# A change to a kernel

A Trainium2 kernel in Tile for eight cores. Each change is traced through the code before it is run; then its result is given, and at the end why.

## The inputs

From the reference program:

~~~python
kernel_name = 'mk_adaln_ffn_d1_seqx_r4_e3c43f'
~~~

The reference program's inputs, by name, type and shape, before any split over the cores:

~~~text
x: bfloat16 [16, 256, 512]
cond_2048: bfloat16 [16, 512]
L0_cond_W_emb: bfloat16 [512, 1024]
L0_cond_b_emb: bfloat16 [1024]
L0_cond_g_norm: bfloat16 [512]
L0_cond_W_qkv: bfloat16 [512, 1536]
L0_cond_g_q: bfloat16 [32]
L0_cond_g_k: bfloat16 [32]
L0_cond_W_out: bfloat16 [512, 512]
L0_ffn_w_fc: bfloat16 [2048, 512]
L0_ffn_w_proj: bfloat16 [512, 2048]
~~~

## The kernel

This version passes the check below.

~~~python
import ml_dtypes
import numpy as np
from concourse import mybir
import concourse.bass as bass
from concourse.libnrt import ArmIdentity
from concourse.kernels.custom_comms.operand import get_peer_info
BF = mybir.dt.bfloat16
F32 = mybir.dt.float32
ALU = mybir.AluOpType
ACT = mybir.ActivationFunctionType
AX = mybir.AxisListType
ALL8 = ("core_a", "core_b", "hbm")
GROUPS = [list(range(8))]
EPS = 1e-6
CLIP = (128.0 - 1e-6) / 128.0
def input_shard_spec():
    return {
        "x": (ALL8, None, None),
        "cond_2048": (ALL8, None),
        "L0_ffn_w_fc": (ALL8, None),
        "L0_ffn_w_proj": (None, ALL8),
    }
def kernel(tc, ins, outs):
    nc = tc.nc
    x_d, cond_d = ins["x"], ins["cond_2048"]
    wemb_d, bemb_d, gn_d = ins["L0_cond_W_emb"], ins["L0_cond_b_emb"], ins["L0_cond_g_norm"]
    wqkv_d, gq_d, gk_d, wout_d = ins["L0_cond_W_qkv"], ins["L0_cond_g_q"], ins["L0_cond_g_k"], ins["L0_cond_W_out"]
    wfc_d, wproj_d = ins["L0_ffn_w_fc"], ins["L0_ffn_w_proj"]
    out_d = outs[0]
    const_np = np.zeros((128, 288), np.float32)
    const_np[:, 0:128] = np.eye(128)
    for p in range(128):
        const_np[p, 128 + p // 32] = 1.0 / 32
        for u in range(4):
            const_np[32 * u + p // 32, 160 + p] = 1.0
    const_d = nc.inline_tensor(const_np.astype(ml_dtypes.bfloat16), name="consts")
    def follow(later, earlier):
        tc.add_manual_dep(later.ins, earlier.ins.name, mybir.DependencyInfo(mybir.DependencyClass.NoSync, mybir.DependencyReason.DATA), reason="issue order")
    with tc.sbuf_pool(name="sb", bufs=1) as sb, tc.sbuf_pool(name="wk", bufs=2) as wk, tc.sbuf_pool(name="w1", bufs=1) as w1, tc.psum_pool(name="ps", bufs=2) as ps:
        with tc.manual_schedule(engines={mybir.EngineType.PE}):
            nc.scalar.preload_act_table_set("natural_log_exp_and_others")
            small = sb.tile([20, 128], BF, name="small")
            gsm = sb.tile([2, 128], BF, name="gsm")
            consts = sb.tile([128, 288], BF, name="consts_sb")
            xt = sb.tile([128, 4, 512], BF, name="xt")
            wemb = sb.tile([128, 4, 1024], BF, name="wemb", tag="early")
            wqkv = sb.tile([128, 4, 1536], BF, name="wqkv")
            wfp = sb.tile([128, 2, 1024], BF, name="wfp")
            wout = sb.tile([128, 4, 512], BF, name="wout")
            wemb_v = wemb_d[:, :].rearrange("(c p) n -> p c n", p=128)
            wqkv_v = wqkv_d[:, :].rearrange("(c p) n -> p c n", p=128)
            x_v = x_d[:, :, :].rearrange("b (t p) d -> p b t d", p=128)
            nc.scalar.dma_start(out=small[0:8, :], in_=cond_d[:, :].rearrange("b (c p) -> (b c) p", p=128))
            nc.scalar.dma_start(out=small[8:16, :], in_=bemb_d[:].rearrange("(c p) -> c p", p=128))
            nc.scalar.dma_start(out=small[16:20, :], in_=gn_d[:].rearrange("(c p) -> c p", p=128))
            nc.sync.dma_start(out=xt[:, 0:2, :], in_=x_v[:, 0])
            nc.sync.dma_start(out=consts[:, 0:128], in_=const_d[:, 0:128])
            nc.sync.dma_start(out=xt[:, 2:4, :], in_=x_v[:, 1])
            nc.sync.dma_start(out=wemb[:, 0:2, :], in_=wemb_v[:, 0:2, :])
            nc.sync.dma_start(out=wemb[:, 2:4, :], in_=wemb_v[:, 2:4, :])
            nc.sync.dma_start(out=gsm[0:1, :].rearrange("o (r d) -> o r d", r=4), in_=gq_d[:].unsqueeze(0).unsqueeze(0).broadcast_to((1, 4, 32)))
            nc.sync.dma_start(out=gsm[1:2, :].rearrange("o (r d) -> o r d", r=4), in_=gk_d[:].unsqueeze(0).unsqueeze(0).broadcast_to((1, 4, 32)))
            nc.sync.dma_start(out=wqkv[:, :, 0:256], in_=wqkv_v[:, :, 0:256])
            nc.sync.dma_start(out=wqkv[:, :, 512:768], in_=wqkv_v[:, :, 512:768])
            nc.sync.dma_start(out=consts[:, 128:288], in_=const_d[:, 128:288])
            nc.sync.dma_start(out=wfp[:, 0, :].rearrange("p (a b) -> p a b", a=2), in_=wfc_d[:, :].rearrange("(a p) d -> p a d", p=128))
            nc.sync.dma_start(out=wfp[:, 1, :].rearrange("p (a b) -> p a b", a=4), in_=wproj_d[:, :].rearrange("(a p) d -> p a d", p=128))
            for col, n in ((1024, 512), (256, 256), (768, 256)):
                nc.sync.dma_start(out=wqkv[:, :, col:col + n], in_=wqkv_v[:, :, col:col + n])
            nc.sync.dma_start(out=wout[:], in_=wout_d[:, :].rearrange("(c p) n -> p c n", p=128))
            ident = consts[:, 0:128]
            blk = consts[:, 128:160]
            sel = consts[:, 160:288]
            ones = sb.tile([128, 512], BF, name="ones")
            nc.vector.memset(ones[:], 1.0)
            onesf = sb.tile([128, 128], F32, name="onesf")
            nc.vector.memset(onesf[:], 1.0)
            epst = sb.tile([128, 1], F32, name="epst")
            nc.vector.memset(epst[:], EPS)
            halfn = sb.tile([128, 4], F32, name="halfn")
            nc.gpsimd.memset(halfn[:], -0.5)
            p_warm = ps.tile([128, 1024], F32, name="p_warm", tag="big")
            def warm(n, src):
                for _ in range(n):
                    nc.tensor.matmul(p_warm[:, 0:256], ones[:, 0:128], src[:, 0:256], start=True, stop=True)
            ssq = sb.tile([128, 4], F32, name="ssq")
            rx = sb.tile([128, 4], F32, name="rx")
            xs = sb.tile([128, 4, 512], BF, name="xs")
            for b in range(2):
                for t in (2 * b, 2 * b + 1):
                    junk = w1.tile([128, 512], BF, name="junk", tag="junk")
                    nc.scalar.activation(junk[:], xt[:, t, :], ACT.Square, accum_out=ssq[:, t:t + 1])
                bs = slice(2 * b, 2 * b + 2)
                nc.scalar.activation(rx[:, bs], ssq[:, bs], ACT.Ln, bias=epst[:], scale=1.0 / 512)
                nc.scalar.activation(rx[:, bs], rx[:, bs], ACT.Exp, scale=-0.5)
                for t in (2 * b, 2 * b + 1):
                    nc.vector.tensor_scalar(xs[:, t, :], xt[:, t, :], rx[:, t:t + 1], None, ALU.mult)
            warm(24, ones)
            p_small = ps.tile([128, 20], BF, name="p_small", tag="sm")
            nc.tensor.transpose(p_small[:], small[0:20, :], ident[0:20, 0:20])
            smT = sb.tile([128, 20], F32, name="smT")
            nc.vector.tensor_copy(smT[:], p_small[:])
            condT = sb.tile([128, 8], BF, name="condT")
            nc.vector.tensor_copy(condT[:], p_small[:, 0:8])
            xm = sb.tile([128, 4, 512], BF, name="xm")
            p_xs = []
            for b in range(2):
                p_x = ps.tile([128, 4, 256], BF, name="p_x", tag="mid")
                for c in range(4):
                    for t in range(2):
                        nc.tensor.transpose(p_x[:, c, t * 128:(t + 1) * 128], xs[:, 2 * b + t, c * 128:(c + 1) * 128], ident)
                p_xs.append(p_x)
            p_ss = ps.tile([128, 8, 2], F32, name="p_ss", tag="sm")
            for j in range(8):
                for c in range(4):
                    nc.tensor.matmul(p_ss[:, j, :], wemb[:, c, j * 128:(j + 1) * 128], condT[:].rearrange("p (b c) -> p c b", b=2)[:, c, :], start=(c == 0), stop=(c == 3))
            ss = sb.tile([128, 8, 2], F32, name="ss")
            nc.vector.tensor_tensor(ss[:], p_ss[:], smT[:, 8:16].unsqueeze(2).broadcast_to((128, 8, 2)), ALU.add)
            aa = sb.tile([128, 4, 2], F32, name="aa")
            nc.vector.scalar_tensor_tensor(aa[:], ss[:, 0:4, :], 1.0, smT[:, 16:20].unsqueeze(2).broadcast_to((128, 4, 2)), ALU.add, ALU.mult)
            warm(14, xs[:, 3, :])
            for b in range(2):
                bt = slice(b * 256, (b + 1) * 256)
                for c in range(4):
                    if c % 2 == 0 or (b, c) == (1, 3):
                        last_v = nc.vector.tensor_scalar(xm[:, c, bt], p_xs[b][:, c, :], aa[:, c, b:b + 1], ss[:, 4 + c, b:b + 1], ALU.mult, ALU.add)
                    else:
                        last_a = nc.scalar.activation(xm[:, c, bt], p_xs[b][:, c, :], ACT.Identity, scale=aa[:, c, b:b + 1], bias=ss[:, 4 + c, b:b + 1])
            p_g = ps.tile([128, 2], BF, name="p_g", tag="sm")
            nc.tensor.transpose(p_g[:], gsm[:], ident[0:2, 0:2])
            gT = sb.tile([128, 2], F32, name="gT")
            nc.vector.tensor_copy(gT[:], p_g[:])
            gqk = sb.tile([128, 1], F32, name="gqk")
            nc.vector.tensor_tensor(gqk[:], gT[:, 0:1], gT[:, 1:2], ALU.mult)
            asum = sb.tile([128, 2], F32, name="asum")
            allsum = sb.tile([1, 8, 2], F32, name="allsum")
            gam = sb.tile([128, 2], F32, name="gam")
            thr = sb.tile([128, 2], F32, name="thr")
            nthr = sb.tile([128, 2], F32, name="nthr")
            wT = sb.tile([128, 2, 1024], BF, name="wT")
            wall = sb.tile([128, 8, 2048], BF, name="wall")
            def w_sum():
                junkw = w1.tile([128, 1024], BF, name="junkw", tag="junk")
                follow(nc.vector.tensor_reduce(asum[:, 0:1], wfp[:, 0, :], AX.X, ALU.add, apply_absolute_value=True), last_v)
                follow(nc.scalar.activation(junkw[:], wfp[:, 1, :], ACT.Abs, accum_out=asum[:, 1:2]), last_a)
                p_as = ps.tile([128, 2], F32, name="p_as", tag="sm")
                nc.tensor.matmul(p_as[:], onesf[:], asum[:], start=True, stop=True)
                mysum = sb.tile([1, 2], F32, name="mysum")
                nc.vector.tensor_copy(mysum[:], p_as[0:1, :])
                with tc.collective(replica_groups=GROUPS, shared_outs=[allsum[:]], sems=1) as cc:
                    (recv,) = cc.sems
                    inc = cc.remote_dma_broadcast_einops(allsum[:], mysum[:], remote_sem=recv, repeat="R p f -> S p R f")
                    cc.wait_inc(recv, inc, acquire=[allsum[:]])
            def w_thr():
                p_gm = ps.tile([128, 8, 2], F32, name="p_gm", tag="sm")
                nc.tensor.matmul(p_gm[:].rearrange("p a b -> p (a b)"), onesf[0:1, :], allsum[:].rearrange("p a b -> p (a b)"), start=True, stop=True)
                gsum = sb.tile([128, 2], F32, name="gsum")
                nc.vector.tensor_reduce(gsum[:], p_gm[:].rearrange("p a b -> p b a"), AX.X, ALU.add)
                nc.vector.tensor_scalar(gam[:], gsum[:], 1.0 / (2048 * 512), None, ALU.mult)
                nc.vector.tensor_scalar(thr[:], gam[:], EPS, 0.5, ALU.add, ALU.mult)
                nc.vector.tensor_scalar(nthr[:], thr[:], -1.0, None, ALU.mult)
            def w_ternary(i):
                eng = nc.vector if i == 0 else nc.gpsimd
                neg = wk.tile([128, 1024], BF, name="neg", tag="hc")
                eng.tensor_scalar(neg[:], wfp[:, i, :], nthr[:, i:i + 1], None, ALU.is_lt)
                pos = wk.tile([128, 1024], BF, name="pos", tag="hh")
                eng.tensor_scalar(pos[:], wfp[:, i, :], thr[:, i:i + 1], None, ALU.is_gt)
                wtn = wk.tile([128, 1024], BF, name="wtn", tag="hT")
                eng.tensor_tensor(wtn[:], pos[:], neg[:], ALU.subtract)
                return wtn
            def w_trans(i, wtn):
                p_w = ps.tile([128, 1024], BF, name="p_w", tag="mid")
                if i == 0:
                    for c in range(4):
                        for a in range(2):
                            nc.tensor.transpose(p_w[:, c * 256 + a * 128:c * 256 + (a + 1) * 128], wtn[:, a * 512 + c * 128:a * 512 + (c + 1) * 128], ident)
                    nc.vector.tensor_copy(wT[:, i, :], p_w[:])
                else:
                    for c in range(2):
                        for a in range(4):
                            nc.tensor.transpose(p_w[:, c * 512 + a * 128:c * 512 + (a + 1) * 128], wtn[:, a * 256 + c * 128:a * 256 + (c + 1) * 128], ident)
                    nc.vector.tensor_copy(wT[:, i, :], p_w[:])
            def w_send():
                with tc.collective(replica_groups=GROUPS, shared_outs=[wall[:]], sems=1) as cc:
                    (recv,) = cc.sems
                    inc = cc.remote_dma_broadcast_einops(wall[:], wT[:].rearrange("p a b -> p (a b)"), remote_sem=recv, repeat="R p f -> S p R f")
                    cc.wait_inc(recv, inc, acquire=[wall[:]])
            qT = sb.tile([128, 4, 512], BF, name="qT")
            kT = sb.tile([128, 4, 512], BF, name="kT")
            vt = sb.tile([128, 4, 512], BF, name="vt")
            oT = sb.tile([128, 4, 512], BF, name="oT")
            def emit_v(t):
                p_v = ps.tile([128, 512], F32, name="p_v", tag="mid")
                for c in range(4):
                    nc.tensor.matmul(p_v[:], xm[:, c, t * 128:(t + 1) * 128], wqkv[:, c, 1024:1536], start=(c == 0), stop=(c == 3))
                if t < 2:
                    nc.scalar.copy(vt[:, t, :], p_v[:])
                else:
                    nc.vector.tensor_copy(vt[:, t, :], p_v[:])
            raws, rss = {}, {}
            def qk_a(g, parts=(0, 1)):
                if 0 in parts:
                    raws[g] = sb.tile([128, 2, 512], BF, name=f"raw{g}"), wk.tile([128, 2, 512], BF, name="sq")
                rw, sq = raws[g]
                if g < 2:
                    p_q = ps.tile([128, 2, 512], F32, name="p_q", tag="big")
                    outs_ = [p_q[:, i, :] for i in range(2)]
                else:
                    outs_ = {i: ps.tile([128, 512], F32, name="p_q1", tag="mid")[:] for i in parts}
                for i in parts:
                    col = i * 512 + g * 128
                    for c in range(4):
                        nc.tensor.matmul(outs_[i], wqkv[:, c, col:col + 128], xm[:, c, :], start=(c == 0), stop=(c == 3))
                if g < 2:
                    if g == 0:
                        nc.scalar.copy(rw[:], p_q[:])
                    else:
                        nc.vector.tensor_copy(rw[:], p_q[:])
                    nc.vector.tensor_tensor(sq[:], rw[:], rw[:], ALU.mult)
                else:
                    for i in parts:
                        if g == 2:
                            nc.scalar.copy(rw[:, i, :], outs_[i])
                        else:
                            nc.vector.tensor_copy(rw[:, i, :], outs_[i])
                        nc.vector.tensor_tensor(sq[:, i, :], rw[:, i, :], rw[:, i, :], ALU.mult)
            def qk_m(gs):
                n = 64 * len(gs)
                p_ms = ps.tile([128, 512], F32, name="p_ms", tag="sm")
                for u in range(2 * len(gs)):
                    nc.tensor.matmul(p_ms[32 * u:32 * u + 32, :], blk, raws[gs[u // 2]][1][:, u % 2, :], start=True, stop=True, tile_position=(0, 32 * u))
                lnm = wk.tile([128, 512], F32, name="lnm", tag="h")
                nc.scalar.activation(lnm[0:n, :], p_ms[0:n, :], ACT.Ln, bias=epst[0:n, :])
                rs = wk.tile([128, 512], BF, name="rs")
                nc.scalar.activation(rs[0:n, :], lnm[0:n, :], ACT.Exp, scale=-0.5)
                for k, g in enumerate(gs):
                    rss[g] = rs, 2 * k
            def qk_b(g):
                rs, u0 = rss[g]
                pbs = [ps.tile([128, 512], F32, name="p_b", tag="mid") for i in range(2)]
                for i in range(2):
                    r = slice(32 * (u0 + i), 32 * (u0 + i) + 32)
                    nc.tensor.matmul(pbs[i][:], sel[r, :], rs[r, :], start=True, stop=True, tile_position=(32 * (u0 + i), 0))
                nc.vector.tensor_tensor(qT[:, g, :], raws[g][0][:, 0, :], pbs[0][:], ALU.mult)
                nc.vector.scalar_tensor_tensor(kT[:, g, :], raws[g][0][:, 1, :], gqk[:], pbs[1][:], ALU.mult, ALU.mult)
            live = {}
            def L(b, g):
                pts = []
                for hp in range(2):
                    p_l = ps.tile([128, 2, 2, 256], F32, name="p_l", tag="big")
                    for j2 in range(2):
                        j = hp * 2 + j2
                        r = slice(32 * j, 32 * j + 32)
                        for kt in range(2):
                            k0 = b * 256 + kt * 128
                            nc.tensor.matmul(p_l[:, j2, kt, :], kT[r, g, k0:k0 + 128], qT[r, g, b * 256:(b + 1) * 256], start=True, stop=True, tile_position=(32 * j, 0))
                    pt = wk.tile([128, 2, 2, 256], BF, name=f"pt{hp}")
                    exp_ops.append(nc.scalar.activation(pt[:], p_l[:], ACT.Exp, scale=32.0 ** -0.5))
                    pts.append(pt)
                live[b, g] = pts
            exp_ops = []
            def P(b, g):
                pts = live.pop((b, g))
                p_o = ps.tile([128, 2, 256], F32, name="p_o", tag="sm")
                for z in range(2):
                    for kt in range(2):
                        for j in range(4):
                            r = slice(32 * j, 32 * j + 32)
                            h = 4 * g + j
                            w = vt[:, 2 * b + kt, h * 32:(h + 1) * 32] if z == 0 else ones[:, 0:32]
                            nc.tensor.matmul(p_o[r, z, :], w, pts[j // 2][:, j % 2, kt, :], start=(kt == 0), stop=(kt == 1), tile_position=(0, 32 * j))
                rec = wk.tile([128, 256], F32, name="rec")
                if (b, g) in ((0, 0), (0, 1), (1, 0)):
                    nc.vector.reciprocal(rec[:], p_o[:, 1, :])
                else:
                    lns = wk.tile([128, 256], F32, name="lns")
                    nc.scalar.activation(lns[:], p_o[:, 1, :], ACT.Ln)
                    exp_ops.append(nc.scalar.activation(rec[:], lns[:], ACT.Exp, scale=-1.0))
                nc.vector.tensor_tensor(oT[:, g, b * 256:(b + 1) * 256], rec[:], p_o[:, 0, :], ALU.mult)
            xhT = sb.tile([128, 4, 512], BF, name="xhT")
            mv1 = sb.tile([128, 4, 2], F32, name="mv1")
            r1 = sb.tile([128, 4], F32, name="r1")
            s1 = sb.tile([128, 4], F32, name="s1")
            xhs = {}
            def absmax(ga):
                nc.vector.tensor_scalar(ga[:, 1:2], ga[:, 3:4], -1.0, ga[:, 2:3], ALU.mult, ALU.max)
                nc.vector.tensor_scalar(ga[:, 0:1], ga[:, 1:2], CLIP, None, ALU.mult)
                nc.vector.tensor_scalar(ga[:, 1:2], ga[:, 1:2], -CLIP, None, ALU.mult)
            def emit_y(t):
                p_y = ps.tile([128, 512], F32, name="p_y", tag="mid")
                for c in range(4):
                    nc.tensor.matmul(p_y[:], oT[:, c, t * 128:(t + 1) * 128], wout[:, c, :], start=(c == 0), stop=False)
                for c in range(4):
                    nc.tensor.matmul(p_y[:, c * 128:(c + 1) * 128], oT[:, c, t * 128:(t + 1) * 128], ident, start=False, stop=(c == 3))
                st = wk.tile([128, 6], F32, name="st")
                nc.vector.bn_stats(st[:], p_y[:])
                nc.vector.bn_aggr(mv1[:, t, :], st[:])
                xc = wk.tile([128, 512], BF, name="xc")
                ga = wk.tile([128, 4], F32, name="ga")
                nc.vector.tensor_scalar(xc[:], p_y[:], mv1[:, t, 0:1], -1e30, ALU.subtract, ALU.max, accum_out=ga[:, 2:3])
                junkm = w1.tile([128, 512], BF, name="junkm", tag="junkm")
                nc.vector.tensor_scalar(junkm[:], xc[:], 1.0, 1e30, ALU.mult, ALU.min, accum_out=ga[:, 3:4])
                absmax(ga)
                xh = wk.tile([128, 512], BF, name="xh")
                nc.vector.tensor_scalar(xh[:], xc[:], ga[:, 0:1], ga[:, 1:2], ALU.min, ALU.max)
                xhs[t] = xh
            def y_trans(t):
                p_t = ps.tile([128, 4, 128], BF, name="p_t", tag="mid")
                for c in range(4):
                    nc.tensor.transpose(p_t[:, c, :], xhs[t][:, c * 128:(c + 1) * 128], ident)
                nc.vector.tensor_copy(xhT[:, :, t * 128:(t + 1) * 128], p_t[:])
                nc.vector.tensor_scalar(r1[:, t:t + 1], mv1[:, t, 1:2], EPS, None, ALU.add)
                nc.gpsimd.tensor_tensor(r1[:, t:t + 1], r1[:, t:t + 1], halfn[:, t:t + 1], ALU.pow)
                nc.vector.tensor_scalar(s1[:, t:t + 1], r1[:, t:t + 1], gam[:, 0:1], None, ALU.mult)
            wfcv = wall[:, :, 0:1024].rearrange("p r (c o) -> p r c o", c=4)
            wprv = wall[:, :, 1024:2048].rearrange("p r (c o) -> p r c o", c=2)
            gat = [sb.tile([128, 8, 512], BF, name=f"gat{t}", tag="early" if t == 3 else f"gat{t}") for t in range(4)]
            res = sb.tile([128, 4, 512], BF, name="res")
            out_v = out_d[:, :, :].rearrange("(r b) (t p) d -> p b t r d", b=2, p=128)
            hst, hhs, hTs, pfs = {}, {}, {}, {}
            def fc(t, half):
                if half == 0:
                    hst[t] = wk.tile([128, 2, 1024], BF, name="h"), wk.tile([128, 2], F32, name="hs")
                h, hs = hst[t]
                p_h = ps.tile([128, 2, 512], F32, name="p_h", tag="big")
                for q in range(2):
                    r = (half * 2 + q) * 2
                    for c in range(4):
                        nc.tensor.matmul(p_h[:, q, :].rearrange("p (a b) -> p a b", a=2), xhT[:, c, t * 128:(t + 1) * 128], wfcv[:, r:r + 2, c, :], start=(c == 0), stop=(c == 3))
                gl = nc.scalar.activation(h[:, half, :], p_h[:].rearrange("p a b -> p (a b)"), ACT.Gelu, scale=s1[:, t:t + 1], accum_out=hs[:, half:half + 1])
                for e in exp_ops[-2:]:
                    follow(gl, e)
                if half == 0:
                    return
                m2 = wk.tile([128, 1], F32, name="m2")
                nc.vector.tensor_scalar(m2[:], hs[:, 0:1], hs[:, 1:2], 1.0 / 2048, ALU.add, ALU.mult)
                hc = wk.tile([128, 2048], BF, name="hc")
                ga = wk.tile([128, 4], F32, name="ga2")
                nc.vector.tensor_scalar(hc[:], h[:].rearrange("p a b -> p (a b)"), m2[:], -1e30, ALU.subtract, ALU.max, accum_out=ga[:, 2:3])
                junkm = w1.tile([128, 2048], BF, name="junkm2", tag="junkm")
                nc.vector.tensor_scalar(junkm[:], hc[:], 1.0, 1e30, ALU.mult, ALU.min, accum_out=ga[:, 3:4])
                absmax(ga)
                hh = wk.tile([128, 2048], BF, name="hh")
                nc.vector.tensor_scalar(hh[:], hc[:], ga[:, 0:1], ga[:, 1:2], ALU.min, ALU.max)
                vs = wk.tile([128, 1], F32, name="vs")
                junk2 = w1.tile([128, 2048], BF, name="junk2", tag="junk")
                nc.scalar.activation(junk2[:], hc[:], ACT.Square, accum_out=vs[:])
                r2 = wk.tile([128, 1], F32, name="r2")
                nc.vector.tensor_scalar(r2[:], vs[:], 1.0 / 2048, EPS, ALU.mult, ALU.add)
                nc.gpsimd.tensor_tensor(r2[:], r2[:], halfn[:, 0:1], ALU.pow)
                s2 = wk.tile([128, 1], F32, name="s2")
                nc.vector.tensor_scalar(s2[:], r2[:], gam[:, 1:2], None, ALU.mult)
                hhs[t] = hh, s2
            def T(t):
                hh, s2 = hhs[t]
                hTs[t] = hT = wk.tile([128, 16, 128], BF, name="hT")
                for q in range(2):
                    p_t = ps.tile([128, 8, 128], BF, name="p_t2", tag="mid")
                    for c in range(8):
                        nc.tensor.transpose(p_t[:, c, :], hh[:, (q * 8 + c) * 128:(q * 8 + c + 1) * 128], ident)
                    nc.scalar.copy(hT[:, q * 8:(q + 1) * 8, :], p_t[:])
            def proj(t, half):
                hh, s2 = hhs[t]
                if half == 0:
                    pfs[t] = ps.tile([128, 512], F32, name="p_f", tag="sm")
                for c in range(8 * half, 8 * half + 8):
                    nc.tensor.matmul(pfs[t][:], hTs[t][:, c, :], wprv[:, c // 2, c % 2, :], start=(c == 0), stop=(c == 15))
                if half == 1:
                    nc.vector.scalar_tensor_tensor(res[:, t, :], pfs[t][:], s2[:], xt[:, t, :], ALU.mult, ALU.add)
                    emit_send(t)
            def emit_send(t):
                recv = box[0].sems[t]
                cc = box[0]
                for arm in tc.SwitchCoreId([mybir.EngineType.Pool, mybir.EngineType.SP], n=128):
                    rank = arm.logical % 8
                    base = arm.logical - rank
                    if rank == 0:
                        total = 0
                        for r in range(1, 8):
                            pr = get_peer_info(_pa_of(base + r), arm.pa)
                            total += bin(pr.peer_dma_mask).count("1")
                        cc.wait_entry_barrier(synchronizes=[gat[t][:]])
                        nc.sync.dma_start(out=out_v[:, t // 2, t % 2, 0, :], in_=res[:, t, :])
                        cc.wait_inc(recv, total, acquire=[gat[t][:]])
                        nc.sync.dma_start(out=out_v[:, t // 2, t % 2, 1:8, :], in_=gat[t][:, 1:8, :])
                    else:
                        peer = get_peer_info(arm.pa, _pa_of(base))
                        cc.remote_dma(gat[t][:, rank], res[:, t, :], remote_sem=recv, pid=peer.peer_pid, routing_id=peer.peer_routing_id, dma_engine_mask=peer.peer_dma_mask)
            box = []
            qk_a(0)
            w_sum()
            qk_a(1)
            qk_m([0])
            emit_v(0)
            qk_m([1])
            qk_b(0)
            emit_v(1)
            L(0, 0)
            qk_b(1)
            w_thr()
            qk_a(2, (0,))
            qk_a(2, (1,))
            wt0 = w_ternary(0)
            wt1 = w_ternary(1)
            L(0, 1)
            qk_a(3, (0,))
            P(0, 0)
            qk_m([2])
            qk_a(3, (1,))
            emit_v(2)
            L(1, 0)
            P(0, 1)
            qk_b(2)
            emit_v(3)
            qk_m([3])
            w_trans(0, wt0)
            L(0, 2)
            P(1, 0)
            qk_b(3)
            w_trans(1, wt1)
            w_send()
            L(0, 3)
            P(0, 2)
            L(1, 1)
            P(0, 3)
            L(1, 2)
            emit_y(0)
            P(1, 1)
            L(1, 3)
            emit_y(1)
            P(1, 2)
            P(1, 3)
            y_trans(0)
            fc(0, 0)
            y_trans(1)
            fc(0, 1)
            emit_y(2)
            emit_y(3)
            fc(1, 0)
            fc(1, 1)
            T(0)
            with tc.collective(replica_groups=GROUPS, shared_outs=[g[:] for g in gat], sems=4) as cc:
                box.append(cc)
                y_trans(2)
                fc(2, 0)
                proj(0, 0)
                proj(0, 1)
                y_trans(3)
                fc(2, 1)
                T(1)
                fc(3, 0)
                proj(1, 0)
                T(2)
                fc(3, 1)
                proj(1, 1)
                proj(2, 0)
                T(3)
                proj(2, 1)
                proj(3, 0)
                proj(3, 1)
_PA = {}
def _pa_of(logical):
    if not _PA:
        for k in range(128):
            a = ArmIdentity(k, n=128)
            _PA[a.logical] = a.pa
    return _PA[logical]
~~~

## The check

Each version is built for the chip and then run in the instruction-level simulator with its race detector on. The run must end, and the outputs must be finite and agree with the reference within bounds. A version can fail by a data race, a semaphore race, a deadlock, NaN or inf, wrong values, a read of memory that it has not written, or a refusal by the build. The simulator fills memory that was never written with NaN and refuses most reads of bytes that still belong to an earlier tile. Tile gives a tile its slot at its first write; tiles of one tag take their slots in the order in which the code first writes them, while other ready work may be reordered; a deadlock over slots is found when the kernel is built.

## Change 1, to the kernel above

~~~diff
--- before.py
+++ after.py
@@ -37,7 +37,7 @@
     def follow(later, earlier):
         tc.add_manual_dep(later.ins, earlier.ins.name, mybir.DependencyInfo(mybir.DependencyClass.NoSync, mybir.DependencyReason.DATA), reason="issue order")
     with tc.sbuf_pool(name="sb", bufs=1) as sb, tc.sbuf_pool(name="wk", bufs=2) as wk, tc.sbuf_pool(name="w1", bufs=1) as w1, tc.psum_pool(name="ps", bufs=2) as ps:
-        with tc.manual_schedule(engines={mybir.EngineType.PE}):
+        with tc.manual_schedule(engines={mybir.EngineType.PE, mybir.EngineType.Activation, mybir.EngineType.DVE}):
             nc.scalar.preload_act_table_set("natural_log_exp_and_others")
             small = sb.tile([20, 128], BF, name="small")
             gsm = sb.tile([2, 128], BF, name="gsm")
@@ -219,10 +219,7 @@
                     nc.vector.tensor_tensor(sq[:], rw[:], rw[:], ALU.mult)
                 else:
                     for i in parts:
-                        if g == 2:
-                            nc.scalar.copy(rw[:, i, :], outs_[i])
-                        else:
-                            nc.vector.tensor_copy(rw[:, i, :], outs_[i])
+                        nc.scalar.copy(rw[:, i, :], outs_[i])
                         nc.vector.tensor_tensor(sq[:, i, :], rw[:, i, :], rw[:, i, :], ALU.mult)
             def qk_m(gs):
                 n = 64 * len(gs)
@@ -270,7 +267,7 @@
                             w = vt[:, 2 * b + kt, h * 32:(h + 1) * 32] if z == 0 else ones[:, 0:32]
                             nc.tensor.matmul(p_o[r, z, :], w, pts[j // 2][:, j % 2, kt, :], start=(kt == 0), stop=(kt == 1), tile_position=(0, 32 * j))
                 rec = wk.tile([128, 256], F32, name="rec")
-                if (b, g) in ((0, 0), (0, 1), (1, 0)):
+                if (b, g) in ((1, 0), (0, 2)):
                     nc.vector.reciprocal(rec[:], p_o[:, 1, :])
                 else:
                     lns = wk.tile([128, 256], F32, name="lns")
@@ -392,29 +389,29 @@
             qk_a(1)
             qk_m([0])
             emit_v(0)
+            qk_b(0)
             qk_m([1])
-            qk_b(0)
             emit_v(1)
             L(0, 0)
             qk_b(1)
             w_thr()
             qk_a(2, (0,))
+            L(0, 1)
             qk_a(2, (1,))
+            wt1 = w_ternary(1)
+            P(0, 0)
             wt0 = w_ternary(0)
-            wt1 = w_ternary(1)
-            L(0, 1)
+            qk_m([2])
             qk_a(3, (0,))
-            P(0, 0)
-            qk_m([2])
+            L(1, 0)
             qk_a(3, (1,))
-            emit_v(2)
-            L(1, 0)
             P(0, 1)
             qk_b(2)
+            emit_v(2)
+            w_trans(0, wt0)
+            qk_m([3])
+            L(0, 2)
             emit_v(3)
-            qk_m([3])
-            w_trans(0, wt0)
-            L(0, 2)
             P(1, 0)
             qk_b(3)
             w_trans(1, wt1)
@@ -424,17 +421,17 @@
             L(1, 1)
             P(0, 3)
             L(1, 2)
+            P(1, 1)
             emit_y(0)
-            P(1, 1)
             L(1, 3)
+            P(1, 2)
             emit_y(1)
-            P(1, 2)
+            y_trans(0)
             P(1, 3)
-            y_trans(0)
             fc(0, 0)
             y_trans(1)
+            emit_y(2)
             fc(0, 1)
-            emit_y(2)
             emit_y(3)
             fc(1, 0)
             fc(1, 1)
@@ -445,9 +442,9 @@
                 fc(2, 0)
                 proj(0, 0)
                 proj(0, 1)
+                T(1)
                 y_trans(3)
                 fc(2, 1)
-                T(1)
                 fc(3, 0)
                 proj(1, 0)
                 T(2)
~~~

### Trace

1. The diff, hunk by hunk.
 - `manual_schedule` now covers PE, Activation and DVE.
 - `qk_a` copies groups 2 and 3 from PSUM `mid` to `rw` on ScalarE only.
 - In `P`, (1,0) and (0,2) use `reciprocal`; the others take Ln then Exp through `lns`.
 - First reordering: `qk_b(0)`, `L(0,1)`, both `w_ternary`, `P(0,0)`, `qk_m([2])`, `L(1,0)`, `emit_v(2)`, `emit_v(3)`, `w_trans(0)`, `qk_m([3])`. Tags are `mid`, `sm`, `big`, `pt0/1`, `rs`, `sq`, `h`, `rec`, `lns`, `hc/hh/hT`.
 - Second reordering: `P(1,1)`, `P(1,2)`, `y_trans(0)` and `emit_y(2)` move.
 - Third: `T(1)` moves before `y_trans(3)`.

2. Can fixed order on three engines close a cycle? All three follow one written sequence, so a cycle needs a tile whose slot is freed only by a later instruction. Each tag is counted below.

3. `pt0` and `pt1` have 2 slots, taken in `L` and freed in `P`. First trips: L00, L01 (live 2), P00, L10 (2), P01. Middle: L02 (live 10 and 02), P10, L03, P02, L11, P03, L12. Last: P11, L13 (live 12 and 13), P12, P13. The count never reaches 3.

4. `mid` has 2 slots of one bank. Both `p_x` are read by the `xm` loop before `emit_v(0)`. `qk_b` writes two `p_b` and reads both in its own body. `qk_a(2|3,(i,))` writes one `p_q1` and copies it at once. `p_v`, `p_w`, `p_y`, `p_t` and `p_t2` are also drained where written. Nothing is held across a moved call.

5. `sm`: `p_ms`, `p_gm` and `p_o` are drained inside their functions. `p_f` lives from `proj(t,0)` to `proj(t,1)`, with no second `proj` tile between. `big`: `p_warm` has its last matmul before `qk_a(0)`; `p_l` and `p_h` are drained by the following activation. Both close.

6. `sq` and `rs`, 2 slots each. The third `sq` (g=2) needs `qk_m([0])` finished, which is earlier; the fourth needs `qk_m([1])`. The third `rs`, in `qk_m([2])`, needs `qk_b(0)`; the fourth needs `qk_b(1)`. All are earlier. `lnm` shares `h` and is read by the next Exp.

7. Does the exchanged ternary order confuse `hc/hh/hT`? `wt1` on GpSimd takes the first slot, `wt0` on DVE the second; both need only `thr` and `nthr` from `w_thr`. All operands are SBUF, so GpSimd can reach them. Calls still pass `w_trans(0, wt0)` and `w_trans(1, wt1)`, so names bind correctly. Both precede `w_send`, so `wT` is complete.

8. Data readiness. L01 needs `qT/kT` group 1, from `qk_b(1)`. P00 and P01 need `vt` 0 and 1, written by `emit_v(0)` and `emit_v(1)`. P10 needs `vt` 2 and 3; `emit_v(2)` and `emit_v(3)` both stand before it. L02 follows `qk_b(2)`, L03 follows `qk_b(3)`.

9. `emit_y(0)` and `emit_y(1)` read `oT` columns 0 to 255, all groups, after P00 to P03. `emit_y(2)` reads b=1, after P13. `xh` has 2 slots: y0, y1, transpose 0, transpose 1, y2, y3, transpose 2, transpose 3. y2 reuses the slot freed by transpose 0 and y3 the one freed by transpose 1.

10. Tail. `fc(2,0)` needs `h` of t=0 freed by `fc(0,1)`. `fc(2,1)` takes the `hh` slot freed by `T(0)`; `fc(3,1)` the one freed by `T(1)`. `T(1)` takes the `hT` slot of `wt1`, freed by `w_trans(1)`. `T(2)` takes that of `T(0)`, freed by `proj(0,1)`; `T(3)` follows `proj(1,1)`. In `w1`, `junk` is ScalarE only and `junkm` DVE only, both in order.

11. Engine and value checks. The ScalarE copy reads PSUM fp32 and writes SBUF bf16, legal by the Trainium skill's PSUM page. `lns` is fp32, written just before its Exp, and the denominators are sums of exponentials, so positive. Every Ln and Exp precedes the first Gelu, so the `follow` edges point backward in ScalarE order.

12. Could DVE block on GpSimd for ever? `s1` waits for a `pow` on GpSimd, possibly behind `w_send`'s wait. The sends need `wT`, whose DVE copies are earlier on every core. Later `pow` results may sit behind `emit_send(0)`; peers send without needing rank 0's later results. No cycle shows.

13. Forecast: a pass. The riskiest access is `L(0,1)` writing `pt` while L00 is live, closed by two slots and `P(0,0)` before `L(1,0)`. What remains is unprinted handling of collectives beside a manual order on ScalarE and DVE.

Verdict before the run: it passes the check (chance of passing: 85 in 100).

### Result

The version deadlocked.

~~~text
concourse.bass_interp.DeadlockException: Deadlock detected!
Tile s2_1330 (needed by I-1331, InstTensorScalarPtr from kernel.py::349) is waiting for a slot of tag 's2' (without tag= or offset=, a tile's tag is its name) of pool 'wk' (bufs=2); all of that tag's slots are held by s2_1258, s2_959.
Tile p_f_1734 (needed by I-1735, InstMatmult from kernel.py::364) is waiting for a slot of tag 'sm' of pool 'ps' (bufs=2); all of that tag's slots are held by p_f_1272, p_f_1518.
If the tiles on a line above must be live at the same time, raise bufs= for their tag or give some of them another tag.
Core 0, ins I-1340, InstTensorScalarPtr from kernel.py::366 deadlocked waiting for instruction I-1331, InstTensorScalarPtr from kernel.py::349 to start in instruction I-1340
Core 0, ins I-1341, BassTileSwitchBlock from kernel.py::371 deadlocked waiting for instruction I-1340, InstTensorScalarPtr from kernel.py::366 to complete in instruction I-1341
Core 0, ins I-1556, InstTensorScalarPtr from kernel.py::366 deadlocked waiting for instruction I-1340, InstTensorScalarPtr from kernel.py::366 to start in instruction I-1556
Core 0, ins I-1557, BassTileSwitchBlock from kernel.py::371 deadlocked waiting for instruction I-1556, InstTensorScalarPtr from kernel.py::366 to complete in instruction I-1557
Core 0, ins I-1557, BassTileSwitchBlock from kernel.py::371 deadlocked waiting for instruction I-1501, InstRemoteDMAHostgenTriggerAnt from kernel.py::385 to start in instruction I-1557
Core 0, ins I-1557, BassTileSwitchBlock from kernel.py::371 deadlocked waiting for instruction I-1413, InstRemoteDMAHostgenTriggerAnt from kernel.py::385 to start in instruction I-1557
Core 0, ins I-1557, BassTileSwitchBlock from kernel.py::371 deadlocked waiting for instruction I-1476, InstRemoteWaitInc from kernel.py::381 to start in instruction I-1557
[cut]
~~~

## Trying a fix

The uncut top lines suffice. `s2_1330`, written by I-1331 (line 349), waits for tag `s2`, held by `s2_1258` and `s2_959`. By the call order these are likely the tiles of t=3, t=2 and t=1. `fc(t, 1)` writes `s2`, and only the `res` operation in `proj(t, 1)` ends its use. `fc(3, 1)` stands before `proj(1, 1)`, so three are live in a pool with `bufs=2`. Adding DVE to `manual_schedule` set this off: I-1340 (line 366), the read that would free t=1, must now wait for I-1331 to start. `p_f_1734` is a consequence: `p_f_1272` also needs I-1340. Steps 2 to 10 never counted `s2`. A repair must give t=3 a slot independent of I-1340. A tag per t does so without altering the new order. `hh` and `hT` have their two-tile spans freed in time.

~~~diff
--- before.py
+++ after.py
@@ -346,5 +346,5 @@
                 nc.vector.tensor_scalar(r2[:], vs[:], 1.0 / 2048, EPS, ALU.mult, ALU.add)
                 nc.gpsimd.tensor_tensor(r2[:], r2[:], halfn[:, 0:1], ALU.pow)
-                s2 = wk.tile([128, 1], F32, name="s2")
+                s2 = wk.tile([128, 1], F32, name=f"s2_{t}")
                 nc.vector.tensor_scalar(s2[:], r2[:], gam[:, 1:2], None, ALU.mult)
                 hhs[t] = hh, s2
~~~

Each t gets its own tag, so the `s2` write in `fc(3, 1)` needs no earlier release; `proj(1, 1)` can then run and free its `p_f` for t=3. The cost is three more tags of two small slots, against an estimated 196 KiB per partition in use. The printed waits name no other tile. What remains is a race or a runtime wait around the sends that the build failure hid. Chance of passing: 88 in 100.

The patched version passed the check.

The pass confirms that the `s2` slots closed the cycle and that no second fault stood behind it; the patched version was not run on a chip. It cures the fault and keeps the whole change, its call order and the fixed order on three engines. It gives up a little SBUF: `wk` still has `bufs=2`, so each of the four tags reserves two slots for one tile. The try says that a repair must give t=3 a slot independent of I-1340, which is too strict: writing `proj(1, 1)` before `fc(3, 1)` would also put the freeing read of `s2` ahead of the write that needs the slot, at the price of changing the new order.

## Why change 1 failed

The rule that decides the case is that a tile needs a free slot at its first write, which the check states. An engine in manual order cannot bring forward the later read that would free one. The same order of `fc(3, 1)` before `proj(1, 1)` stands in the passing kernel. There only PE was in manual order, so the scheduler could place the DVE read of `s2` for t=1 before the DVE write for t=3. The build stops while the instructions are being ordered, so nothing reaches a chip.

The trace in hindsight. Step 10 failed. It checked `h`, `hh` and `hT` through the tail ("`fc(3,1)` the one freed by `T(1)`") but left out `s2`, which `fc` writes beside `hh`. Step 2's "Each tag is counted below" was therefore false; `r2`, `vs` and `m2` are counted in no step either, though their use ends inside `fc`. `T` only unpacks `s2`; the device read is in `proj(t, 1)`. Writer and reader are both `nc.vector`, so step 2's own test would have exposed the cycle.

Step 12 speaks of GpSimd work "behind `w_send`'s wait"; `cc.wait_inc` by default executes nothing and holds no engine. Its "No cycle shows" was also drawn without the `s2` count. Step 13 put the riskiest access at `pt`, whose count was sound, and placed the remaining doubt in unprinted handling of collectives, while the deciding lines were printed.

To carry over. When a change puts another engine under `manual_schedule`, recount every rotating tag that this engine writes or reads, small per-row scalars included, and compare the last reader of tile n with the first write of tile n+bufs in written order.
